# A change to a kernel

A Trainium2 kernel in raw Bass. Each change is traced through the code before it is run; then its result is given, and at the end why.

## The inputs

The reference program's inputs, by name, type and shape:

~~~text
L0_attn_x: float32 [4, 512, 128]
L0_attn_norm_w: float32 [128]
L0_attn_Wq: float32 [128, 128]
L0_attn_Wk: float32 [128, 128]
L0_attn_Wv: float32 [128, 128]
L0_attn_Wbeta: float32 [8, 128]
L0_attn_bbeta: float32 [8]
L0_attn_Wig: float32 [8, 128]
L0_attn_big: float32 [8]
L0_attn_Wog: float32 [8, 128]
L0_attn_bog: float32 [8]
L0_attn_Wout: float32 [128, 128]
L0_attn_bout: float32 [128]
L0_ffn_weight: float32 [128, 128]
L0_ffn_aux_weight1: float32 [128, 128]
L0_ffn_aux_weight2: float32 [128, 128]
L0_ffn_bias: float32 [128]
L1_attn_weight: float32 [2048, 128]
L1_ffn_router_w: float32 [128, 8]
L1_ffn_router_b: float32 [8]
L1_ffn_w1: float32 [8, 128, 512]
L1_ffn_b1: float32 [8, 512]
L1_ffn_w2: float32 [8, 512, 128]
L1_ffn_b2: float32 [8, 128]
L1_ffn_game_emb: float32 [8, 128]
L2_attn_w_qkv: float32 [128, 384]
L2_attn_wo: float32 [128, 128]
L2_attn_lambda_q1: float32 [8]
L2_attn_lambda_q2: float32 [8]
L2_attn_lambda_k1: float32 [8]
L2_attn_lambda_k2: float32 [8]
L2_attn_norm_w: float32 [16, 8]
L2_ffn_router_w: float32 [8, 128]
L2_ffn_w1: float32 [8, 128, 512]
L2_ffn_w2: float32 [8, 512, 128]
L3_attn_Wq: float32 [128, 128]
L3_attn_Wk: float32 [128, 128]
L3_attn_Wv: float32 [128, 128]
L3_attn_norm_w: float32 [8, 16]
L3_attn_Wo: float32 [128, 128]
L3_attn_bo: float32 [128]
L3_attn_diff_weight: float32 []
L3_ffn_gate_w: float32 [128, 8]
L3_ffn_w1: float32 [8, 128, 64]
L3_ffn_w2: float32 [8, 64, 128]
L3_ffn_w3: float32 [8, 128, 64]
~~~

## The kernel

This version passes the check below. Parts that the changes do not touch are left out, as marked.

~~~python
from contextlib import ExitStack
import numpy as np
import concourse.bass as bass
from concourse import mybir
F32 = mybir.dt.float32
I32 = mybir.dt.int32
U32 = mybir.dt.uint32
BF16 = mybir.dt.bfloat16
ALU = mybir.AluOpType
ACT = mybir.ActivationFunctionType
AX = mybir.AxisListType.X
P = 128
B, L, C = 4, 512, 128
NT = B * L // P
TB = L // P
# ... lines 16 to 24 left out
FIXED = {k: 16 + E * E + P + k * NT + 1 + 2 * n for k, n in SLOT_TILES.items()}
# ... lines 26 to 28 left out
        self.sem = ctx.enter_context(nc.semaphore(name))
        self.start = 0
    def at(self, n):
        return n + self.start
# ... lines 33 to 35 left out
    def passed(self, n):
        self.start += n
class Chain:
    def __init__(self, eng, signal, base=0):
        self.eng, self.counted, self.base, self.n = eng, signal, base, 0
# ... lines 41 to 55 left out
    half = DH0 // 2
# ... lines 57 to 91 left out
class Kernel:
    def __init__(self, nc, ctx, a, out):
# ... lines 94 to 97 left out
        sb = self.sb
        self.X = sb("X", [P, NT, C])
        self.N = sb("N", [P, NT, C])
        self.nT = sb("nT", [P, NT * P])
# ... lines 102 to 106 left out
        self.psum = ctx.enter_context(nc.psum_tensor("psum", [P, 8, 512], F32))
        self.banks = [self.psum[:, i, :] for i in range(8)]
# ... lines 109 to 123 left out
        self.fixed = self.semaphore_of("da_fixed")
# ... lines 125 to 138 left out
    def sb(self, name, shape, dt=F32, ctx=None):
        return (ctx or self.ctx).enter_context(self.nc.sbuf_tensor(name, shape, dt))
# ... lines 141 to 228 left out
        S = self.norm
# ... lines 230 to 235 left out
        S = self.norm
# ... lines 237 to 241 left out
        S = self.norm
# ... lines 243 to 249 left out
        if kind not in self.parts:
# ... lines 251 to 271 left out
        S, banks = self.ahead, self.banks
# ... lines 273 to 293 left out
        S = self.ahead
# ... lines 295 to 301 left out
        S, rs = self.norm, self.rs
# ... lines 303 to 308 left out
        S, rs = self.norm, self.rs
# ... lines 310 to 317 left out
        S = self.norm
# ... lines 319 to 322 left out
        S, rs = self.norm, self.rs
# ... lines 324 to 337 left out
        S, rs = self.norm, self.rs
# ... lines 339 to 343 left out
        S = self.norm
# ... lines 345 to 352 left out
    def norm_turn(self, pe, b):
        S = self.norm
        self.norm_rows_done(pe, b)
        for j in range(TB):
            last = pe.transpose(self.banks[b][:, j * P:(j + 1) * P], self.N[:, b * TB + j, :], self.ident[:])
        last.then_inc(S["turned"].sem, 1)
    def norm_rows_done(self, eng, b):
        S = self.norm
# ... lines 361 to 363 left out
    def norm_ready(self, pe, b):
        pe.wait_ge(self.norm["ready"].sem, self.norm["ready"].at(b + 1))
    def norm_passed(self):
        S = self.norm
# ... lines 368 to 393 left out
        w, banks, X = self.f0w, self.banks, self.X
# ... lines 395 to 479 left out
    def gla(self):
        nc, a, X, nT, banks, psum = self.nc, self.a, self.X, self.nT, self.banks, self.psum
        stage = ExitStack()
        def sb(name, shape, dt=F32):
            return self.sb(f"g_{name}", shape, dt, stage)
# ... lines 485 to 489 left out
        WA, NWC, GB, WO, BO, COS, SIN, UPTO, AFTER, FUT, HM, BM, QUART, HR = self.gla_w.values()
# ... lines 491 to 525 left out
        written = self.semaphore_of("da_written0")
# ... lines 527 to 530 left out
        S = {n: self.semaphore_of(f"gla_{n}") for n in names + loop_names}
# ... lines 532 to 536 left out
                sp.wait_ge(S["split"].sem, 1)
# ... lines 538 to 611 left out
                dve.tensor_tensor(CP[:, 2], CR[:, 0], CP[:, 1], ALU.subtract).then_inc(S["split"].sem, 1)
# ... lines 613 to 654 left out
                def spread(it):
                    need(pool, "qkTc", it, 1)
                    pool.tensor_tensor(QX[:, it.p], QKT[:, it.p, 0:P].unsqueeze(1).broadcast_to([P, 4, P]),
                                       QUART[:].unsqueeze(2).broadcast_to([P, 4, P]), ALU.mult
                                       ).then_inc(S["expand"].sem, 1)
                    need(pool, "eft", it, 1)
                    pool.tensor_tensor(QE[:, it.p], QKT[:, it.p, 0:P], EFT[:, it.p], ALU.mult
                                       ).then_inc(S["grown"].sem, 1)
# ... lines 663 to 846 left out
    def moe(self, kind, half):
        nc, a, X, N, nT, rt, banks = self.nc, self.a, self.X, self.N, self.nT, self.rt, self.banks
        one, K = kind == 1, kind
# ... lines 850 to 854 left out
        IN_FLIGHT, OUT_FLIGHT = 6, 4
        stage = ExitStack()
        def sb(name, shape, dt=F32):
            return self.scratch(f"m_{name}", shape, dt, stage)
        fixed = sb("fixed", [P, FIXED[kind]])
# ... lines 860 to 896 left out
        aux = []
# ... lines 898 to 918 left out
        S = {n: self.semaphore_of(f"moe_{n}") for n in names}
# ... lines 920 to 922 left out
        gathered = [self.semaphore_of(f"moe_gathered{i}") for i in range(IN_FLIGHT)]
        scattered = [self.semaphore_of(f"moe_scattered{i}") for i in range(OUT_FLIGHT)]
        back = [self.semaphore_of(f"batch_in{b}") for b in range(B)]
        at = 0
# ... lines 927 to 939 left out
        with nc.Block() as block:
# ... lines 941 to 1042 left out
                pe.wait_ge(S["placed"].sem, S["placed"].at(1))
                for m in range(M):
                    pe.wait_ge(S["spread"].sem, S["spread"].at(m + 1))
                    last = pe.matmul(banks[2][:, 0:2 * R], OHS[:, m, :], RHS[:, m].rearrange("p a r -> p (a r)"),
                                     start=(m == 0), stop=(m == M - 1))
                last.then_inc(S["inverted"].sem, 1)
# ... lines 1049 to 1132 left out
            def _(dve):
# ... lines 1134 to 1191 left out
                                      ).then_inc(S["spread"].sem, 1)
                dve.wait_ge(S["inverted"].sem, S["inverted"].at(1))
# ... lines 1194 to 1229 left out
                def xt(r):
# ... lines 1231 to 1233 left out
                    src = turn_at(r)
# ... lines 1235 to 1319 left out
    def ffn3(self):
        nc, X, nT, cw, rt, rs, banks = self.nc, self.X, self.nT, self.cw, self.rt, self.rs, self.banks
# ... lines 1322 to 1337 left out
        S = {n: self.semaphore_of(f"f3_{n}") for n in "cols ct parts expand z tanh h".split()}
        S |= {n: self.semaphore_of(f"moe_{n}") for n in ("spread", "constants")}
# ... lines 1340 to 1345 left out
        with nc.Block() as block:
# ... lines 1347 to 1386 left out
                        pe.wait_ge(S["spread"].sem, S["spread"].at(u - 1))
# ... lines 1388 to 1424 left out
            def _(act):
# ... lines 1426 to 1438 left out
                def spread(u):
                    act.wait_ge(S["expand"].sem, S["expand"].at(u + 1))
                    if u >= 2:
                        act.wait_ge(S["z"].sem, S["z"].at(u - 1))
                    act.activation(CX[:, u % 2, :], banks[u % 2], ACT.Copy).then_inc(S["spread"].sem, 1)
# ... lines 1444 to 1502 left out
                    dve.wait_ge(S["spread"].sem, S["spread"].at(u + 1))
# ... lines 1504 to 1558 left out
    def diff_attention(self, kind):
        nc, a, X, N, nT, psum, banks = self.nc, self.a, self.X, self.N, self.nT, self.psum, self.banks
        width, dims = {2: (32, 4), 3: (64, 8)}[kind]
        slots = P // width
# ... lines 1563 to 1566 left out
        DV = 2 * dims
# ... lines 1568 to 1570 left out
        per_bg = per_b // GROUP
        copies = (((0, (0, 1, 2)), (1, (3, 5)), (2, (4,))), ((0, (2, 3, 4)), (1, (1, 5)), (2, (0,))))
# ... lines 1573 to 1579 stand in the diff
        MIX = sb("MIX", [P, 4])
        half_slots = slots // 2
# ... lines 1582 to 1584 left out
        QS = sb("QS", [P, buffers, 8, L], BF16)
        KM = sb("KM", [P, buffers, 8, half_slots, L], BF16)
# ... lines 1587 to 1591 left out
        V = sb("V", [P, NT, C])
        VST = sb("VST", [P, 2, TB, 2, 32])
        OT = sb("OT", [P, L])
        OS = sb("OS", [P, 2, TB, 4 * per_b, W])
# ... lines 1596 to 1601 stand in the diff
        eps = 1e-6 if kind == 2 else float(np.finfo(np.float32).eps)
        ONT = V[:].rearrange("p t c -> p (t c)")
        TUNED = REST[:, 0, :].rearrange("p (t c) -> p t c", c=C)
        aux = [(WQK[:], f"wqk{kind}"), (WV[:], f"wv{kind}"), (WO[:], f"wo{kind}"), (NW[:], f"nw{kind}")]
        BO = None
        if kind == 2:
# ... lines 1608 to 1610 left out
            aux.append((LAM[:].rearrange("p a b -> p (a b)"), "lam"))
        else:
# ... lines 1613 to 1619 stand in the diff
        written = [self.semaphore_of(f"da_written{s}") for s in range(2)]
        stacked = [self.semaphore_of(f"da_stacked{h}") for h in range(4)]
        quarter = self.semaphore_of("da_first_quarter")
        filled = self.semaphore_of("da_filled")
        zeroed = self.semaphore_of("da_zeroed")
        fresh = self.norm["fresh"]
        step, root_in, root, ready, proj, turned, copied = (
            self.semaphore_of(f"out_{n}") for n in "step sqrt_in sqrt_out ready proj turned taken".split())
        fixed = self.fixed
# ... lines 1629 to 1643 left out
        PAIRED = {2: False, 3: False}[kind]
        PW = 2 if PAIRED else 1
        PK = 16 // PW
        PEAKS = 2 if PAIRED else 3
        LEAD = 24 // PW
# ... lines 1649 to 1654 left out
        AT_TAKE_LAST = 7
# ... lines 1656 to 1661 stand in the diff
            return n // GROUP if n >= 0 and n % GROUP == GROUP - 1 else None
# ... lines 1663 to 1675 left out
        def bank_of(u):
            return banks[RING[turn[u] % len(RING)]]
        def peaks_at(p):
            return psum[:, p % PEAKS * PW:p % PEAKS * PW + PW, :]
        def where(n, j):
            b, g = divmod(n, per_b)
            slot = j % slots
            rows = slice(slot // half_slots * 64, slot // half_slots * 64 + 64)
            return rows, b % buffers, g * stacks + j // slots, slot % half_slots
        MAPS = {2: (0, 2, 1, 3), 3: (0, 1, 2, 3)}[kind]
        AT_TURN = (9, 10, 11)
        after = turn[("gather", groups - 1, 0)]
# ... lines 1688 to 1697 left out
        def keep(eng, u):
            b, g = divmod(u, per_bg)
            eng.wait_ge(S["gathered"].sem, S["gathered"].at(u + 1))
            if ACT_KEEPS and b >= 2 and g == 0:
                eng.wait_ge(S["post"].sem, S["post"].at(6 * (b - 2) + 3))
            turned_out = bank_of(("gather", u, 0)).rearrange("p (t j s) -> p t j s", t=TB, j=4)
            for q in range(GROUP):
                at = 4 * (GROUP * g + q)
                rows_out, rows_in = OS[:, b % 2, :, at:at + 4, :], turned_out[:, :, :, 16 * q:16 * q + W]
                if ACT_KEEPS:
                    last = eng.activation(rows_out, rows_in, ACT.Copy)
# ... lines 1709 to 1714 stand in the diff
                done = ("qk_high", "qk_mid", "qk_low")
                load(sp)
                for b in range(B):
# ... lines 1718 to 1728 left out
                    for h in range(2):
                        if b >= buffers:
                            last = (b - buffers) * per_b + (h + 1) * per_b // 2 - 1
                            sp.wait_ge(S["score"].sem, at16("score", last, 15))
                        if b == 0 and h == 1:
                            sp.wait_ge(stacked[0].sem, stacked[0].at(16 * 2 * slots))
                        half = slice(4 * h, 4 * h + 4)
                        for j in range(slots):
                            to = slice(j * width, (j + 1) * width)
                            for s, dst in ((0, QS[to, b % buffers, half, :]), (1, KM[to, b % buffers, half, j % half_slots, :])):
# ... lines 1739 to 1745 stand in the diff
                                sp.dma_start(QS[j * width:(j + 1) * width, 0, 2:4, :],
                                             scratch[0, 0].rearrange("c (d k g) t -> k (c d) g t", k=slots, g=8)[j, :, 2:4, :]
                                             ).then_inc(stacked[0].sem, 16)
                if kind == 2:
                    self.load_f3(sp)
                if self.fetches:
                    sp.wait_ge(S["value"].sem, S["value"].at(items - 1))
# ... lines 1753 to 1755 left out
            def _(pe):
                def bank_free(u):
# ... lines 1758 to 1762 left out
                        pe.wait_ge(S["exp"].sem, at16("exp", user[1], user[2]))
# ... lines 1764 to 1767 left out
                    else:
                        pe.wait_ge(S["qk_rest"].sem, S["qk_rest"].at(2 * user[1] + user[2] + 1))
                def project(b, s, out):
                    pe.matmul(out, WQK[:, s, :], nT[:, b * L:(b + 1) * L], start=True, stop=True
                              ).then_inc(S["qk_proj"].sem, 1)
# ... lines 1773 to 1778 stand in the diff
                    if n and n % (per_b // 2) == 0 and i == 0:
# ... lines 1780 to 1795 stand in the diff
                    bank_free(("place", n, s))
                    out = bank_of(("place", n, s))
                    _, buf, g, _ = where(n, s * slots)
                    pe.matmul(out, self.identb[:], QS[:, buf, g, :], start=True, stop=False)
# ... lines 1800 to 1802 left out
                    last.then_inc(S["placed"].sem, 1)
                def score(n, i):
                    kt, at = divmod(i, 4)
# ... lines 1806 to 1808 left out
                    r, buf, g, m = where(n, MAPS[at])
                    pe.matmul(bank_of(("score", n, i)), KM[r, buf, g, m, kt * P:(kt + 1) * P],
                              QM[r, n % 2, MAPS[at] // slots, :], start=True, stop=True).then_inc(S["score"].sem, 1)
                def value(n, c):
                    pe.wait_ge(S["exp"].sem, at16("exp", n, 4 * c + 3))
                    if c == 0:
                        pe.wait_ge(S["vstage"].sem, S["vstage"].at(n + 1))
                        if n and n % GROUP == 0:
                            pe.wait_ge(S["taken"].sem, S["taken"].at(n // GROUP))
                    for j in range(4):
                        last = pe.matmul(banks[4][32 * j:32 * j + 32, :], VST[:, n % 2, c, j // 2, :],
                                         EX[:, n % 2, c, j, :], start=c == 0 and n % GROUP == 0,
                                         stop=c == TB - 1 and ended(n) is not None)
                    if c == TB - 1:
                        last.then_inc(S["value"].sem, 1)
                def gather(u):
                    pe.wait_ge(S["taken"].sem, S["taken"].at(u + 1))
                    bank_free(("gather", u, 0))
                    out = bank_of(("gather", u, 0))
                    for qt in range(TB):
                        last = pe.transpose(out[:, qt * P:(qt + 1) * P], OT[:, qt * P:(qt + 1) * P], self.ident[:])
                    last.then_inc(S["gathered"].sem, 1)
                def vectors(b):
# ... lines 1832 to 1838 stand in the diff
                    if b == 0:
                        pe.wait_ge(S["reduced"].sem, S["reduced"].at(PK * items))
# ... lines 1841 to 1848 left out
                            pe.wait_ge(S["reduced"].sem, S["reduced"].at(PK * items))
# ... lines 1850 to 1860 left out
                self.norm_turn(pe, 0)
                self.norm_turn(pe, 1)
                pe.wait_ge(first.sem, first.at(16))
# ... lines 1864 to 1879 stand in the diff
                    peak(*divmod(p, PK))
                for n in range(items):
                    for i in range(16):
                        for p in range(PK * n + LEAD, min(PK * (n + 1) + LEAD, PK * items)):
# ... lines 1884 to 1933 left out
            def _(act):
                def high(b, s, src):
                    act.wait_ge(S["qk_proj"].sem, S["qk_proj"].at(2 * b + s + 1))
                    if b:
                        act.wait_ge(written[s].sem, written[s].at(16 * len(copies[s]) * b))
                    act.activation(PART[:, s, 0, :], src, ACT.Copy).then_inc(S["qk_high"].sem, 1)
                def mid(b, s):
                    act.wait_ge(S["qk_rest"].sem, S["qk_rest"].at(2 * b + s + 1))
                    act.activation(PART[:, s, 1, :], REST[:, s, :], ACT.Copy).then_inc(S["qk_mid"].sem, 1)
                def exp(n, i):
                    kt, j = divmod(i, 4)
                    if i == 0 and n >= 2:
                        act.wait_ge(S["value"].sem, S["value"].at(n - 1))
                    act.wait_ge(S["score"].sem, at16("score", n, i))
                    act.activation(EX[:, n % 2, kt, MAPS[j], :], bank_of(("score", n, i)), ACT.Exp,
                                   scale=SM_SCALE).then_inc(S["exp"].sem, 1)
                def shift(n, s):
                    act.wait_ge(S["placed"].sem, S["placed"].at(stacks * n + s + 1))
                    if n >= 2:
                        act.wait_ge(S["score"].sem, at16("score", n - 2, 15))
# ... lines 1954 to 1956 left out
                    act.wait_ge(S["value"].sem, S["value"].at(GROUP * (u + 1)))
                    if u:
                        act.wait_ge(S["gathered"].sem, S["gathered"].at(u))
                    act.activation(OT[:], banks[4], ACT.Copy).then_inc(S["taken"].sem, 1)
# ... lines 1961 to 1974 left out
                for s in range(2):
# ... lines 1976 to 2003 stand in the diff
                    for i in range(16):
                        exp(n, i)
# ... lines 2006 to 2035 left out
            def _(dve):
                mixed = Chain(dve, S["mixed"])
                def rest(b, s, src):
                    dve.wait_ge(S["qk_high"].sem, S["qk_high"].at(2 * b + s + 1))
                    if b:
                        dve.wait_ge(S["qk_low"].sem, S["qk_low"].at(2 * b + s - 1))
                    dve.tensor_tensor(REST[:, s, :], src, PART[:, s, 0, :], ALU.subtract
                                      ).then_inc(S["qk_rest"].sem, 1)
                def reduce(n, i):
                    qt, jp = divmod(i, 4 // PW)
                    if i == 0 and n >= 2:
                        dve.wait_ge(S["negated"].sem, S["negated"].at(n - 1))
                    dve.wait_ge(S["peak"].sem, at_peak("peak", n, i))
                    own_maps = MAPS[PW * jp:PW * jp + PW]
                    columns = slice(own_maps[0], own_maps[-1] + 1, max(own_maps[-1] - own_maps[0], 1))
                    dve.tensor_reduce(MAXI[:, n % 2, qt, columns], peaks_at(PK * n + i), AX, ALU.max,
                                      negate=True).then_inc(S["reduced"].sem, 1)
                def post(b, k):
# ... lines 2054 to 2074 left out
                        ins = dve.tensor_tensor(own, on, on, ALU.mult)
                    else:
# ... lines 2077 to 2084 stand in the diff
                                      ).then_inc(S["qk_low"].sem, 1)
                ends = Chain(dve, step)
# ... lines 2087 to 2114 left out
                def seen(b):
                    dve.wait_ge(fresh.sem, fresh.at(b + 1))
# ... lines 2117 to 2123 stand in the diff
                    low(s)
                dve.wait_ge(aload.sem, aload.at(16 * (len(aux) - 1)))
# ... lines 2126 to 2133 stand in the diff
                    dve.tensor_scalar(NW[:], NW[:], 0.2, None, ALU.mult).then_inc(S["weighed"].sem, 1)
                else:
                    mixed.link(dve.tensor_scalar(MIX[:, 1:2], MIX[:, 0:1], -1.0, 1.0, ALU.mult, ALU.add))
                    mixed.link(dve.tensor_scalar(MIX[:, 0:1], MIX[:, 0:1], -1.0, None, ALU.mult))
# ... lines 2138 to 2145 stand in the diff
                            keep(dve, ended(n - 2))
                        for p in range(PK * n + LEAD + i * PK // 8, PK * n + LEAD + (i + 1) * PK // 8):
                            if p < PK * items:
# ... lines 2149 to 2191 left out
            def _(pool):
                def low(b, s):
                    pool.wait_ge(S["qk_mid"].sem, S["qk_mid"].at(2 * b + s + 1))
                    pool.tensor_tensor(PART[:, s, 2, :], REST[:, s, :], PART[:, s, 1, :], ALU.subtract
                                       ).then_inc(S["qk_low"].sem, 1)
                def negate(n):
                    pool.wait_ge(S["reduced"].sem, at_peak("reduced", n, PK - 1))
                    if n:
                        pool.wait_ge(S["placed"].sem, S["placed"].at(stacks * n))
                    nm = NM[:].rearrange("p t (j w) -> p t j w", w=width)
                    pool.tensor_copy(nm[:, :, :, rows], MAXI[:, n % 2]).then_inc(S["high_neg"].sem, 1)
                    pool.wait_ge(S["high_neg"].sem, S["high_neg"].at(n + 1))
                    pool.tensor_tensor(nm[:, :, :, rows + 1], MAXI[:, n % 2], nm[:, :, :, rows], ALU.subtract
                                       ).then_inc(S["negated"].sem, 1)
                def values(n):
# ... lines 2207 to 2211 left out
                    src = V[:, b * TB:(b + 1) * TB, g * 2 * DV:(g + 1) * 2 * DV]
# ... lines 2213 to 2234 left out
                def tune(b):
                    s = slice(b * TB, (b + 1) * TB)
                    to = TUNED if b + 1 == B else ON[:, s, :]
# ... lines 2238 to 2240 left out
                def bias(b):
                    s = slice(b * TB, (b + 1) * TB)
# ... lines 2243 to 2248 stand in the diff
                    if n + 1 < items:
# ... lines 2250 to 2270 left out
        for n in ("qk_proj", "qk_high", "qk_rest", "qk_mid", "qk_low"):
# ... lines 2272 to 2277 stand in the diff
        for n in ("peak", "reduced"):
            S[n].passed(PK * items)
        for n in ("score", "exp"):
# ... lines 2281 to 2316 left out
    def attention1(self):
        nc, a, X, N, nT, psum, banks = self.nc, self.a, self.X, self.N, self.nT, self.psum, self.banks
        slots, width, rows = 2, 64, 48
        per_b = NH1 // slots
        items = B * per_b
        copies = (((0, (0, 1, 2)), (1, (3, 5)), (2, (4,))), ((0, (2, 3, 4)), (1, (1, 5)), (2, (0,))))
# ... lines 2323 to 2329 stand in the diff
        QS = sb("QS", [P, 2, per_b, L], BF16)
        KS = sb("KS", [P, 2, per_b, L], BF16)
# ... lines 2332 to 2341 stand in the diff
        stacked = [self.semaphore_of(f"da_stacked{h}") for h in range(4)]
        quarter = self.semaphore_of("da_first_quarter")
        first = self.first_row
        def load(sp):
            sp.dma_start(ORDER[:], a["order1"]).then_inc(first.sem, 16)
            sp.dma_start(WL[:].rearrange("p h c -> p (h c)"), a["wl1"]).then_inc(aload.sem, 16)
# ... lines 2348 to 2355 left out
        def bank_of(u):
            return banks[turn[u] % 4]
# ... lines 2358 to 2361 left out
        def rows_of(j):
            return slice(j * width, j * width + rows)
        def stack_of(s, b, j, h):
            return pieces_of(s, b, j, slice(4 * h, 4 * h + 4))
        def pieces_of(s, b, j, g):
            return scratch[s, b].rearrange("c (d k g) t -> k (c d) g t", k=slots, g=per_b)[j, :, g, :]
        with nc.Block() as block:
            @block.sync
            def _(sp):
                done = ("qk_high", "qk_mid", "qk_low")
                load(sp)
                for b in range(B):
                    for part in range(3):
                        sp.wait_ge(S[done[part]].sem, S[done[part]].at(b + 1))
                        for s in range(2):
                            for which, at in copies[s]:
                                if which == part:
                                    step = at[1] - at[0] if len(at) > 1 else 1
                                    sp.dma_start(scratch[s, b, at[0]:at[-1] + 1:step].rearrange("c p t -> p c t"),
                                                 PART[:, part].unsqueeze(1).broadcast_to([P, len(at), L])
                                                 ).then_inc(written[s].sem, 16)
                    for s in range(2):
                        sp.wait_ge(written[s].sem, written[s].at(16 * len(copies[s]) * (b + 1)))
                    for h in range(2):
                        if b >= 2:
                            sp.wait_ge(S["score"].sem, at8("score", (b - 2) * per_b + 4 * h + 3, 7))
# ... lines 2388 to 2399 stand in the diff
                                         ).then_inc(stacked[b % 2 * 2 + h].sem, 16)
                            if b or h:
                                sp.dma_start(KS[rows_of(j), b % 2, 4 * h:4 * h + 4, :], stack_of(1, b, j, h)
                                             ).then_inc(stacked[b % 2 * 2 + h].sem, 16)
            @block.tensor
            def _(pe):
                def bank_free(u):
# ... lines 2407 to 2410 left out
                    if user[0] == "score":
                        pe.wait_ge(S["exp"].sem, at8("exp", user[1], user[2]))
# ... lines 2413 to 2424 stand in the diff
                    if i == 0 and n and g % 4 == 0:
                        half = stacked[b % 2 * 2 + g // 4]
# ... lines 2427 to 2433 stand in the diff
                        pe.wait_ge(S["taken"].sem, at2("taken", n - 1, j))
                    pe.wait_ge(S["exp"].sem, at8("exp", n, 7))
                    for kt in range(TB):
                        last = pe.matmul(banks[4 + j], N[:, n // per_b * TB + kt, :], EX[:, n % 2, kt, j, :],
                                         start=kt == 0, stop=kt == TB - 1)
                    last.then_inc(S["value"].sem, 1)
                def gather(n, j):
# ... lines 2441 to 2443 left out
                    if n:
                        pe.wait_ge(S["joined"].sem, at2("joined", n - 1, j))
# ... lines 2446 to 2448 left out
                    last.then_inc(S["gathered"].sem, 1)
                self.norm_turn(pe, 0)
                self.norm_turn(pe, 1)
# ... lines 2452 to 2457 stand in the diff
                for i in range(8):
# ... lines 2459 to 2464 stand in the diff
                        u = ("project", (n + 1) // per_b + 1, 0)
# ... lines 2466 to 2472 stand in the diff
                            gather(n, 0)
                gather(items - 1, 1)
                pe.wait_ge(S["exp"].sem, at8("exp", items - 1, 7))
                self.score_ahead(pe)
            @block.scalar
            def _(act):
# ... lines 2479 to 2487 left out
                def exp(n, i):
                    kt, j = divmod(i, slots)
# ... lines 2490 to 2492 left out
                    act.wait_ge(S["score"].sem, at8("score", n, i))
                    act.activation(EX[:, n % 2, kt, j, :], bank_of(("score", n, i)), ACT.Exp, scale=SM_SCALE,
                                   accum_out=SUMS[:, n % 2, j, kt:kt + 1]).then_inc(S["exp"].sem, 1)
# ... lines 2496 to 2498 left out
                self.norm_take(act, 0)
# ... lines 2500 to 2514 stand in the diff
                        u = ("project", n // per_b + 1, 0)
                        if u in turn and n % per_b == AT_SPLIT and i == 3:
                            high(u[1], bank_of(u))
# ... lines 2518 to 2577 left out
            def _(pool):
                for b in range(1, B):
                    pool.wait_ge(S["qk_mid"].sem, S["qk_mid"].at(b + 1))
                    for s in range(2):
# ... lines 2582 to 2587 stand in the diff
            S[n].passed(8 * items)
        for n in ("value", "taken", "gathered", "joined"):
# ... lines 2590 to 2600 left out
        quarter.passed(16 * 2 * slots)
        stage.close()
def token_tiles(x):
# ... lines 2604 to 2609 stand in the diff
    i = {k: np.asarray(v) for k, v in i.items()}
    a = {"x": token_tiles(i["L0_attn_x"])}
# ... lines 2612 to 2623 left out
    for n in (1, 2):
        down = i[f"L{n}_ffn_w2"].reshape(E, IT, P, C).transpose(0, 2, 1, 3).reshape(E, P, IT * C)
        a[f"w_{n}"] = np.concatenate([i[f"L{n}_ffn_w1"], down], axis=2)
    w1, w3 = (i[f"L3_ffn_{w}"].transpose(1, 0, 2).reshape(C, E * H3) for w in ("w1", "w3"))
    a["f3w"] = np.stack([w1, w3], axis=1)
# ... lines 2629 to 2639 stand in the diff
    a["lam"] = everywhere(np.concatenate([i[f"L2_attn_lambda_{n}"] for n in ("q1", "q2", "k1", "k2")]))
# ... lines 2641 to 2658 left out
~~~

## The check

Each version is built for the chip and then run in the instruction-level simulator with its race detector on. The run must end, and the outputs must be finite and agree with the reference within bounds. A version can fail by a data race, a semaphore race, a deadlock, NaN or inf, wrong values, a read of memory that it has not written, or a refusal by the build. The simulator fills memory that was never written with NaN and refuses most reads of bytes that still belong to an earlier tile.

## Change 1, to the kernel above

~~~diff
--- before.py
+++ after.py
@@ -1573,7 +1573,7 @@
         stage = ExitStack()
         def sb(name, shape, dt=F32):
             return self.sb(f"{name}_{kind}", shape, dt, stage)
-        WQK = sb("WQK", [P, 2, P])
+        WQK = sb("WQK", [P, 4, P])
         WV = sb("WV", [P, C])
         WO = sb("WO", [P, C])
         NW = sb("NW", [P, C] if kind == 2 else [P, 1])
@@ -1596,6 +1596,7 @@
         INV = sb("INV", [P, TB, 4 * per_b])
         TMP = sb("TMP", [P, TB, 4 * per_b, DV])
         RM = sb("RM", [P, 3, NT * 16])
+        FIRST = TMP[:].rearrange("p t x d -> p (t x d)").rearrange("p (s l) -> p s l", s=2)
         ON = N
         own = TMP[:].rearrange("p t x d -> p (t x d)")[:, 0:TB * C]
         G = {2: 16, 3: 1}[kind]
@@ -1613,7 +1614,7 @@
             BO = sb("BO", [P, C])
             aux += [(BO[:], "bo"), (MIX[:, 0:1], "dw")]
         scratch = self.parts_of(kind)
-        names = ("qk_proj qk_high qk_rest qk_mid qk_low vproj vready lam_dot peak reduced high_neg negated placed "
+        names = ("first_proj first_copied qk_proj qk_high qk_rest qk_mid qk_low vproj vready lam_dot peak reduced high_neg negated placed "
                  "shifted score exp vstage value taken gathered kept post mixed weighed tuned").split()
         S = {n: self.semaphore_of(f"at_{n}") for n in names}
         aload = self.semaphore_of("stage_load")
@@ -1656,6 +1657,7 @@
         AT_GATHER = {2: 3, 3: 6}[kind]
         AT_KEEP = 4
         AT_PROJECT = (3, 7)
+        AT_VECTORS = (2, 5, 8, 11)
         ACT_KEEPS = kind == 2
         AT_KEEP_ACT = AT_GATHER + 1
         def ended(n):
@@ -1709,6 +1711,8 @@
                 else:
                     last = eng.tensor_copy(rows_out, rows_in)
             last.then_inc(S["kept"].sem, 1)
+        def clear(eng, j):
+            eng.memset(KM[j * width:(j + 1) * width, 0, :, 1 - j % half_slots, :], 0.0).then_inc(zeroed.sem, 1)
         with nc.Block() as block:
             @block.sync
             def _(sp):
@@ -1739,7 +1743,7 @@
                                 src = scratch[s, b].rearrange("c (d k g) t -> k (c d) g t", k=slots, g=8)[j, :, half, :]
                                 if b == 0 and h == 0 and s == 0:
                                     sp.dma_start(dst[:, 0:2], src[:, 0:2]).then_inc(quarter.sem, 16)
-                                elif b or s == 0:
+                                elif b or h or s == 0:
                                     sp.dma_start(dst, src).then_inc(stacked[b % 2 * 2 + h].sem, 16)
                         if b == 0 and h == 0:
                             for j in range(slots):
@@ -1773,6 +1777,10 @@
                 def peak(n, i):
                     qt, jp = divmod(i, 4 // PW)
                     if n == 0 and i == 0:
+                        pe.wait_ge(S["first_copied"].sem, S["first_copied"].at(2))
+                    if n == 0 and i == 2:
+                        self.norm_ready(pe, 2)
+                    if n == 1 and i == 0:
                         pe.wait_ge(quarter.sem, quarter.at(16 * 2 * slots))
                     if n == per_b // 4 and i == 0:
                         pe.wait_ge(stacked[0].sem, stacked[0].at(16 * 2 * slots))
@@ -1780,16 +1788,20 @@
                         b, h = divmod(2 * n // per_b, 2)
                         half = stacked[b % 2 * 2 + h]
                         pe.wait_ge(half.sem, half.at(16 * 2 * slots * (b // 2 + 1)))
-                    if kind == 2 and i == 0 and n == 0:
+                    if kind == 2 and i == 0 and n == 1:
                         pe.wait_ge(zeroed.sem, zeroed.at(slots))
                     if kind == 2 and i == 0 and n == per_b:
                         pe.wait_ge(filled.sem, filled.at(2 + slots))
                     if PK * n + i >= PEAKS:
                         pe.wait_ge(S["reduced"].sem, at_peak("reduced", n, i - PEAKS))
                     for k in range(PW):
-                        r, buf, g, m = where(n, MAPS[PW * jp + k])
-                        last = pe.matmul(peaks_at(PK * n + i)[:, k, :], QS[r, buf, g, qt * P:(qt + 1) * P], KM[r, buf, g, m, :],
-                                         start=True, stop=True)
+                        j = MAPS[PW * jp + k]
+                        r, buf, g, m = where(n, j)
+                        q, keys = QS[r, buf, g, qt * P:(qt + 1) * P], KM[r, buf, g, m, :]
+                        if n == 0:
+                            r = slice(32 * j, 32 * j + 32)
+                            q, keys = FIRST[r, 0, qt * P:(qt + 1) * P], FIRST[r, 1, :]
+                        last = pe.matmul(peaks_at(PK * n + i)[:, k, :], q, keys, start=True, stop=True)
                     last.then_inc(S["peak"].sem, 1)
                 def place(n, s):
                     pe.wait_ge(S["negated"].sem, S["negated"].at(n + 1))
@@ -1832,7 +1844,7 @@
                     self.norm_ready(pe, b)
                     for j in range(TB):
                         t = b * TB + j
-                        last = pe.matmul(banks[b][:, j * P:(j + 1) * P], nT[:, t * P:(t + 1) * P], WV[:],
+                        last = pe.matmul(banks[4 + b][:, j * P:(j + 1) * P], nT[:, t * P:(t + 1) * P], WV[:],
                                          start=True, stop=True)
                     last.then_inc(S["vproj"].sem, 1)
                 def turn_rows(b):
@@ -1864,16 +1876,21 @@
                 self.norm_ready(pe, 0)
                 for s in range(2):
                     project(0, s, banks[6 + s])
-                pe.wait_ge(aload.sem, aload.at(16 * (len(aux) - 1)))
-                for b in range(B):
-                    vectors(b)
-                    if b + 2 < B:
-                        self.norm_turn(pe, b + 2)
+                for s in range(2):
+                    pe.matmul(banks[4 + s], WQK[:, 2 + s, :], nT[:, 0:L], start=True, stop=True
+                              ).then_inc(S["first_proj"].sem, 1)
+                for b in range(2, B):
+                    self.norm_turn(pe, b)
+                for p in range(LEAD - PEAKS):
+                    peak(*divmod(p, PK))
+                    if p in AT_VECTORS:
+                        if p == AT_VECTORS[0]:
+                            pe.wait_ge(aload.sem, aload.at(16 * (len(aux) - 1)))
+                            pe.wait_ge(S["qk_rest"].sem, S["qk_rest"].at(2))
+                        vectors(AT_VECTORS.index(p))
                 pe.wait_ge(S["vready"].sem, S["vready"].at(B))
                 pe.wait_ge(filled.sem, filled.at(2))
-                for p in range(LEAD - PEAKS):
-                    peak(*divmod(p, PK))
-                pe.wait_ge(S["qk_rest"].sem, S["qk_rest"].at(2))
+                pe.wait_ge(quarter.sem, quarter.at(16 * 2 * slots))
                 for s in range(stacks):
                     place(0, s)
                 for p in range(LEAD - PEAKS, LEAD):
@@ -1976,28 +1993,27 @@
                     high(0, s, banks[6 + s])
                 for s in range(2):
                     mid(0, s)
+                for s in range(2):
+                    act.wait_ge(S["first_proj"].sem, S["first_proj"].at(s + 1))
+                    act.activation(FIRST[:, s, :], banks[4 + s], ACT.Copy).then_inc(S["first_copied"].sem, 1)
                 for b in range(2, B):
                     self.norm_take(act, b)
+                for s in range(2):
+                    act.wait_ge(written[s].sem, written[s].at(16 * len(copies[s])))
+                act.wait_ge(fixed.sem, fixed.at(32 * B))
+                def ask_keys(half, signal):
+                    for j in range(slots):
+                        src = scratch[1, 0].rearrange("c (d k g) t -> k (c d) g t", k=slots, g=8)[j, :, half, :]
+                        act.dma_start(KM[j * width:(j + 1) * width, 0, half, j % half_slots, :], src).then_inc(signal.sem, 16)
+                ask_keys(slice(0, 2), quarter)
+                ask_keys(slice(2, 4), stacked[0])
                 for b in range(B):
                     act.wait_ge(S["vproj"].sem, S["vproj"].at(b + 1))
-                    act.activation(V[:, b * TB:(b + 1) * TB, :].rearrange("p t c -> p (t c)"), banks[b], ACT.Copy
+                    act.activation(V[:, b * TB:(b + 1) * TB, :].rearrange("p t c -> p (t c)"), banks[4 + b], ACT.Copy
                                    ).then_inc(S["vready"].sem, 1)
                 if kind == 2:
                     act.wait_ge(S["lam_dot"].sem, S["lam_dot"].at(1))
                     act.activation(LD[:], LD[:], ACT.Exp).then_inc(S["lam_dot"].sem, 1)
-                for s in range(2):
-                    act.wait_ge(written[s].sem, written[s].at(16 * len(copies[s])))
-                act.wait_ge(fixed.sem, fixed.at(32 * B))
-                for j in range(slots):
-                    src = scratch[1, 0].rearrange("c (d k g) t -> k (c d) g t", k=slots, g=8)[j, :, 0:2, :]
-                    act.dma_start(KM[j * width:(j + 1) * width, 0, 0:2, j % half_slots, :], src).then_inc(quarter.sem, 16)
-                for h in range(2):
-                    if h == 1:
-                        act.wait_ge(stacked[0].sem, stacked[0].at(16 * 2 * slots))
-                    for j in range(slots):
-                        to, half = slice(j * width, (j + 1) * width), slice(4 * h if h else 2, 4 * h + 4)
-                        src = scratch[1, 0].rearrange("c (d k g) t -> k (c d) g t", k=slots, g=8)[j, :, half, :]
-                        act.dma_start(KM[to, 0, half, j % half_slots, :], src).then_inc(stacked[h].sem, 16)
                 for s in range(stacks):
                     shift(0, s)
                 for n in range(items):
@@ -2077,8 +2093,6 @@
                         ins = dve.tensor_reduce(RM[:, 0, b * TB * G:(b + 1) * TB * G],
                                                 own.rearrange("p (x w) -> p x w", w=C // G), AX, ALU.add)
                     ins.then_inc(S["post"].sem, 1)
-                def clear(j):
-                    dve.memset(KM[j * width:(j + 1) * width, 0, :, 1 - j % half_slots, :], 0.0).then_inc(zeroed.sem, 1)
                 def low(s):
                     dve.wait_ge(S["qk_mid"].sem, S["qk_mid"].at(s + 1))
                     dve.tensor_tensor(PART[:, s, 2, :], REST[:, s, :], PART[:, s, 1, :], ALU.subtract
@@ -2117,7 +2131,7 @@
                     self.moments(dve, b)
                 self.norm_rows(dve)
                 if kind == 2:
-                    clear(0)
+                    clear(dve, 0)
                 for s in range(2):
                     rest(0, s, banks[6 + s])
                 for s in range(2):
@@ -2126,8 +2140,9 @@
                 if kind == 2:
                     mixed.link(dve.tensor_tensor(LSC[:], LAM[:, 0:2], LAM[:, 2:4], ALU.mult))
                     dve.tensor_reduce(LD[:], LSC[:], AX, ALU.add).then_inc(S["lam_dot"].sem, 1)
-                    for j in range(1, slots):
-                        clear(j)
+                for p in range(LEAD):
+                    reduce(*divmod(p, PK))
+                if kind == 2:
                     dve.wait_ge(S["lam_dot"].sem, S["lam_dot"].at(2))
                     mixed.link(dve.tensor_tensor(MIX[:, 2:3], LD[:, 1:2], LD[:, 0:1], ALU.subtract))
                     mixed.link(dve.tensor_scalar(MIX[:, 0:1], MIX[:, 2:3], -0.8, None, ALU.add))
@@ -2138,8 +2153,6 @@
                     self.norm_rows_done(dve, B - 1)
                     dve.tensor_scalar(WO[:], WO[:], NW[:, 0:1], None, ALU.mult)
                     dve.tensor_scalar(BO[:], BO[:], MIX[:, 1:2], None, ALU.mult).then_inc(S["weighed"].sem, 1)
-                for p in range(LEAD):
-                    reduce(*divmod(p, PK))
                 for n in range(items):
                     for i in range(8):
                         if not ACT_KEEPS and i == AT_KEEP and ended(n - 2) is not None:
@@ -2243,6 +2256,10 @@
                     pool.wait_ge(S["weighed"].sem, S["weighed"].at(1))
                     pool.tensor_tensor(X[:, s, :], X[:, s, :], BO[:].unsqueeze(1).broadcast_to([P, TB, C]), ALU.add
                                        ).then_inc(S["tuned"].sem, 1)
+                if kind == 2:
+                    for j in range(1, slots):
+                        clear(pool, j)
+                    pool.wait_ge(zeroed.sem, zeroed.at(slots))
                 fill(pool)
                 negate(0)
                 for n in range(items):
@@ -2272,6 +2289,8 @@
             S[n].passed(2 * B)
         for n in ("vproj", "vready"):
             S[n].passed(B)
+        for n in ("first_proj", "first_copied"):
+            S[n].passed(2)
         if kind == 2:
             S["lam_dot"].passed(2)
         S["mixed"].passed(3 if kind == 2 else 2)
@@ -2323,7 +2342,7 @@
         stage = ExitStack()
         def sb(name, shape, dt=F32):
             return self.sb(f"{name}_1", shape, dt, stage)
-        ORDER = sb("ORDER", [P, P])
+        ORDER = sb("ORDER", [P, 2, P])
         WL = sb("WL", [P, NH1, P])
         PART = sb("PART", [P, 3, L], BF16)
         REST = sb("REST", [P, L])
@@ -2332,10 +2351,11 @@
         EX = self.BIG[:, E * 2 * HI:].rearrange("p (n t j l) -> p n t j l", n=2, t=TB, j=slots)
         self.held[1] = None
         OT = sb("OT", [P, slots, L])
+        FIRST = OT[:, 1, :]
         SUMS = sb("SUMS", [P, 2, slots, TB])
         INV = sb("INV", [P, 2, slots, TB])
         scratch = nc.dram_tensor("parts1", (2, B, 6, P, L), BF16).ap()
-        names = "qk_proj qk_high qk_rest qk_mid qk_low score exp value taken gathered joined inverted".split()
+        names = "first_proj first_copied qk_proj qk_high qk_rest qk_mid qk_low score exp value taken gathered joined inverted".split()
         S = {n: self.semaphore_of(f"at_{n}") for n in names}
         aload = self.semaphore_of("stage_load")
         written = [self.semaphore_of(f"da_written{s}") for s in range(2)]
@@ -2388,12 +2408,11 @@
                         if b == 0 and h == 1:
                             sp.wait_ge(stacked[0].sem, stacked[0].at(16 * 2 * slots))
                         if b == 0 and h == 0:
-                            for j in range(slots):
-                                sp.dma_start(QS[rows_of(j), 0, 0:2, :], pieces_of(0, 0, j, slice(0, 2))
-                                             ).then_inc(quarter.sem, 16)
-                            for j in range(slots):
-                                sp.dma_start(QS[rows_of(j), 0, 2:4, :], pieces_of(0, 0, j, slice(2, 4))
-                                             ).then_inc(stacked[0].sem, 16)
+                            for piece, signal in ((slice(0, 2), quarter), (slice(2, 4), stacked[0])):
+                                for s, stack in ((0, QS), (1, KS)):
+                                    for j in range(slots):
+                                        sp.dma_start(stack[rows_of(j), 0, piece, :], pieces_of(s, 0, j, piece)
+                                                     ).then_inc(signal.sem, 16)
                             continue
                         for j in range(slots):
                             sp.dma_start(QS[rows_of(j), b % 2, 4 * h:4 * h + 4, :], stack_of(0, b, j, h)
@@ -2413,12 +2432,14 @@
                     else:
                         pe.wait_ge(S["qk_rest"].sem, S["qk_rest"].at(user[1] + 1))
                 def project(b, out):
-                    pe.matmul(out, ORDER[:], nT[:, b * L:(b + 1) * L], start=True, stop=True
+                    pe.matmul(out, ORDER[:, 0, :], nT[:, b * L:(b + 1) * L], start=True, stop=True
                               ).then_inc(S["qk_proj"].sem, 1)
                 def score(n, i):
                     kt, j = divmod(i, slots)
                     b, g = divmod(n, per_b)
                     if i == 0 and n == 0:
+                        pe.wait_ge(S["first_copied"].sem, S["first_copied"].at(1))
+                    if i == 0 and n == 1:
                         pe.wait_ge(quarter.sem, quarter.at(16 * 2 * slots))
                     if i == 0 and n == 2:
                         pe.wait_ge(stacked[0].sem, stacked[0].at(16 * 2 * slots))
@@ -2427,7 +2448,11 @@
                         pe.wait_ge(half.sem, half.at(16 * 2 * slots * (b // 2 + 1)))
                     bank_free(("score", n, i))
                     r = rows_of(j)
-                    pe.matmul(bank_of(("score", n, i)), KS[r, b % 2, g, kt * P:(kt + 1) * P], QS[r, b % 2, g, :],
+                    keys, q = KS[r, b % 2, g, kt * P:(kt + 1) * P], QS[r, b % 2, g, :]
+                    if n == 0:
+                        r = slice(32 * j, 32 * j + 32)
+                        keys, q = FIRST[r, kt * P:(kt + 1) * P], FIRST[r, :]
+                    pe.matmul(bank_of(("score", n, i)), keys, q,
                               start=True, stop=True).then_inc(S["score"].sem, 1)
                 def value(n, j):
                     if n:
@@ -2452,6 +2477,7 @@
                 pe.wait_ge(first.sem, first.at(16))
                 self.norm_ready(pe, 0)
                 project(0, banks[4])
+                pe.matmul(banks[5], ORDER[:, 1, :], nT[:, 0:L], start=True, stop=True).then_inc(S["first_proj"].sem, 1)
                 for b in range(2, B):
                     self.norm_turn(pe, b)
                 self.norm_ready(pe, B - 1)
@@ -2459,6 +2485,8 @@
                     score(0, i)
                 for n in range(items):
                     for j in range(slots):
+                        if n == 0 and j == 0:
+                            value(n, j)
                         for i in range(4 * j, 4 * j + 4):
                             if n + 1 < items:
                                 score(n + 1, i)
@@ -2466,7 +2494,8 @@
                         if j == 0 and u in turn and (n + 1) % per_b == AT_SPLIT:
                             bank_free(u)
                             project(u[1], bank_of(u))
-                        value(n, j)
+                        if n or j:
+                            value(n, j)
                         if j == 0 and n:
                             gather(n - 1, 1)
                         if j == 1:
@@ -2500,15 +2529,11 @@
                 high(0, banks[4])
                 self.norm_take(act, 1)
                 mid(0)
+                act.wait_ge(S["first_proj"].sem, S["first_proj"].at(1))
+                act.activation(FIRST, banks[5], ACT.Copy).then_inc(S["first_copied"].sem, 1)
                 for b in range(2, B):
                     self.norm_take(act, b)
                 act.preload_act_table(ACT.Exp)
-                for s in range(2):
-                    act.wait_ge(written[s].sem, written[s].at(16 * len(copies[s])))
-                for j in range(slots):
-                    act.dma_start(KS[rows_of(j), 0, 0:2, :], pieces_of(1, 0, j, slice(0, 2))).then_inc(quarter.sem, 16)
-                for j in range(slots):
-                    act.dma_start(KS[rows_of(j), 0, 2:4, :], pieces_of(1, 0, j, slice(2, 4))).then_inc(stacked[0].sem, 16)
                 for n in range(items):
                     for i in range(8):
                         exp(n, i)
@@ -2582,6 +2607,8 @@
                         pool.wait_ge(written[s].sem, written[s].at(16 * len(copies[s]) * b))
                     pool.tensor_tensor(PART[:, 2, :], REST[:], PART[:, 1, :], ALU.subtract
                                        ).then_inc(S["qk_low"].sem, 1)
+        for n in ("first_proj", "first_copied"):
+            S[n].passed(1)
         for n in ("qk_proj", "qk_high", "qk_rest", "qk_mid", "qk_low"):
             S[n].passed(B)
         for n in ("score", "exp"):
@@ -2604,6 +2631,11 @@
     return np.ascontiguousarray(np.asarray(x).reshape(NT, P, C).transpose(1, 0, 2))
 def spread(w, slots, dims):
     return w.reshape(C, 8, slots, dims).transpose(0, 3, 2, 1).reshape(C, C)
+def first_maps(w, maps, dims):
+    out = np.zeros((C, P), np.float32)
+    for j in range(maps):
+        out[:, 32 * j:32 * j + dims] = w[:, j * dims:(j + 1) * dims]
+    return out
 def everywhere(v):
     return np.ascontiguousarray(np.broadcast_to(np.asarray(v).reshape(1, -1), (P, np.asarray(v).size)))
 def layout(i):
@@ -2629,11 +2661,12 @@
     a["f3d"] = i["L3_ffn_w2"].reshape(IT, P, C).transpose(1, 0, 2)
     a["router3"] = i["L3_ffn_gate_w"]
     eye = np.eye(C, dtype=np.float32)
-    a["order1"] = spread(eye, 2, 8)
+    a["order1"] = np.stack([spread(eye, 2, 8), first_maps(eye, 2, 8)], axis=1)
     a["wl1"] = i["L1_attn_weight"].reshape(NH1, C, C).transpose(1, 0, 2).reshape(C, NH1 * C)
     qkv = i["L2_attn_w_qkv"]
-    a["wqk2"] = np.stack([spread(qkv[:, 0:C], 4, 4), spread(qkv[:, C:2 * C], 4, 4)], axis=1)
-    a["wqk3"] = np.stack([spread(i["L3_attn_Wq"].T, 2, 8), spread(i["L3_attn_Wk"].T, 2, 8)], axis=1)
+    q2, k2, q3, k3 = qkv[:, 0:C], qkv[:, C:2 * C], i["L3_attn_Wq"].T, i["L3_attn_Wk"].T
+    a["wqk2"] = np.stack([spread(q2, 4, 4), spread(k2, 4, 4), first_maps(q2, 4, 4), first_maps(k2, 4, 4)], axis=1)
+    a["wqk3"] = np.stack([spread(q3, 2, 8), spread(k3, 2, 8), first_maps(q3, 4, 8), first_maps(k3, 4, 8)], axis=1)
     a["wv2"], a["wv3"] = qkv[:, 2 * C:], i["L3_attn_Wv"].T
     a["wo2"], a["wo3"] = i["L2_attn_wo"], i["L3_attn_Wo"].T
     a["nw2"], a["nw3"] = everywhere(i["L2_attn_norm_w"]), i["L3_attn_norm_w"].reshape(C, 1)
~~~

### Trace

1. Hunks in order.
- `WQK` becomes [P,4,P]. `FIRST` is a [P,2,512] view of `TMP`.
- New semaphores are `first_proj` and `first_copied`. `AT_VECTORS` is (2,5,8,11). `clear` takes an engine.
- SP loads `KM` for b=0, h=1.
- `peak` for n=0 reads `FIRST`, and its waits move to n=1. `vectors` moves to banks 4 to 7.
- PE does first projections into banks 4 and 5, both late turns, then peaks mixed with vectors.
- ACT copies `FIRST` and asks for keys before copying V.
- DVE runs the 24 lead reduces before the mixing work. Pool clears slots 1 to 3.
- Attention 1 gets `ORDER` [P,2,P], `FIRST` in `OT[:,1]`, key loads on SP, scores of item 0 from `FIRST`, and an early `value(0,0)`.
- The host adds `first_maps` and stacks its results.

2. Shapes. Kind 2 has dims 4, DV 8 and four maps per item, so per_b is 8 and `TMP` holds 4·32·8 = 1024 words. Kind 3 has DV 16 and per_b 4, so 4·16·16 = 1024. Both equal 2·512, so the view fits. `WQK[:]` matches the four-way stack, and `ORDER[:]` the two-way one.

3. Does item 0 use the right heads? `spread` indexes head as group·slots + slot. With n=0, `where` gives group j//slots and slot j%slots, hence head j for both kinds. `first_maps` puts head j at columns 32j onward and zeros elsewhere, so all 32 rows of each slice are written and the padding contributes 0. Attention 1 uses heads 0 and 1 for item 0, at rows 0 and 32. The content agrees.

4. Are the 32-row operands legal? They start at 0, 32, 64 and 96, which the Trainium skill's TensorE page lists as row tile starts. Both operands are fp32. Its PSUM page warns that different row tiles must not write one bank at once. Consecutive peaks use p%3, so banks 0, 1, 2, and from p=3 each waits for the reduce of p-3. Attention 1 rotates four banks and waits for `exp` before reuse. No two such tiles share a bank in flight.

5. PSUM bank life in the other stages. The first projections write 4 and 5; ACT copies them, and `peak(0,0)` waits for `first_copied` 2. `vectors(0)` to `vectors(3)` then write 4 to 7 at p=2,5,8,11; before the first, PE waits for `qk_rest` 2. Each `rest` follows its `high`, so banks 6 and 7 have no reader left. Peak 2 writes bank 2, and `norm_ready(pe, 2)` comes just before it. Bank 1 was taken by ACT ahead of its FIRST copies: the printed loop covers only b=2,3, and takes 0 and 1 are in omitted lines. No printed access leaves those banks exposed. Later places come after `vready` reaches 4.

6. Semaphore totals, kind 2 with slots 4. `quarter`: SP adds 4·16 for queries, ACT 4·16 for keys, total 128 = 16·2·slots. `stacked[0]`: SP's 2:4 queries give 64 and `ask_keys(slice(2, 4), stacked[0])` gives 64, total 128. `stacked[1]`: SP issues both s values for h=1, 128 again. Kind 3 halves all of these, as does its wait. Nothing is short.

7. Does SP read scratch for h=1 without ACT's `fixed` wait? SP first waits for `stacked[0]` at its full count. Half of that comes from ACT DMAs issued after `fixed.at(32 * B)`. The order carries over.

8. Peaks 16 to 20 now precede PE's `filled` wait. Do they read unfilled bytes? Peak(1,0) waits for `quarter`, which covers groups 0 and 1. In kind 3 per_b//4 is 1, so it also waits for `stacked[0]`, covering groups 2 and 3. In kind 2 it waits for `zeroed` 4. The KM and QS row slices are whole `width` rows filled by DMA, the other half-slot by `clear`. The body of `fill` is left out; the printed writers cover all bytes that these peaks read.

9. `clear` on Pool. Slots 1 to 3 write the opposite half-slot from the DMA destination, so they do not overlap the loads. DVE gives one increment and Pool three; Pool waits for 4 before `fill`. GpSimd accesses SBUF here, not PSUM.

10. Can the lead deadlock? DVE reaches its reduces after `low` and `aload`. ACT's FIRST copies need the PE projections, and stand behind `mid`, which needs DVE's `rest`; its takes 2 and 3 need turns PE issued before any peak. ACT then waits for `written`, fed by SP from high, mid and low, all before the reduces. Key loads release p=16. PE after p=20 waits for `vready`, given by ACT once `vproj` rises. `place(0)` needs `negated` 1, hence reduced 16, which DVE has by then. Peaks 21 to 23 follow and free DVE for `lam_dot` 2, raised by ACT after the V copies. The chain ends.

11. Overwriting `FIRST`. Pool's `weigh` writes `TMP`, the same bytes, after a wait for DVE's `post`, which DVE issues after it has waited for the item-0 peaks that read them. In attention 1, `OT[:,1]` is rewritten on taking `value(0,1)`, which PE issues after every score of item 0; the TensorE page has matmuls complete in program order. Both overwrites are ordered.

12. Attention 1 counts. `quarter` receives 2 stacks · 2 slots · 16 = 64 and `stacked[0]` the same, equal to 16·2·slots. The first is waited at n=1, the second at n=2. Early `value(0,0)` waits for exp(0,7) and writes bank 4; ACT's exps come after `mid(0)`, which needs the rest that read bank 4. Bank 5 is written by `value(0,1)` after `first_copied`. Value order stays (0,0), (0,1).

13. End accounting: `passed(2)` in the diff stages and `passed(1)` in attention 1 match the increments on both new semaphores. SBUF grows by 1 KiB or 512 B per partition; the total cannot be formed.

14. Forecast: a pass. The riskiest access is the reuse of banks 4 to 7 for V amid the first peaks, closed by the `qk_rest` 2 wait together with `first_copied` 2. What remains open is in omitted lines: the order of early norm takes, and `fill`.

Verdict before the run: it passes the check (chance of passing: 77 in 100).

### Result

The version passed the check. It also gave the right result on a Trainium2 chip.

## Why change 1 passed

A near version failed with a data race:

~~~text
RaceCondition: Serialization hazard (Pool instruction with Q7 core 0 writing SBUF partitions 32-47 then Pool instruction with Q7 core 2 writing SBUF partitions 32-47): the earlier instruction is Pool instruction #244 and engine Pool is only synchronized with Pool instructions through #243 when the current instruction issues; two Q7 cores both reading, or both writing, the same 16 SBUF partitions at the same time can corrupt data and hang the Pool engine (seen on trn2 hardware). Make the Pool engine wait for the earlier instruction's completion before it issues the current one.
Earlier instruction:
[cut]
~~~

From that version to this one:

~~~diff
--- before.py
+++ after.py
@@ -2260,4 +2260,5 @@
                     for j in range(1, slots):
                         clear(pool, j)
+                    pool.wait_ge(zeroed.sem, zeroed.at(slots))
                 fill(pool)
                 negate(0)
~~~

The easiest place to break is the move of `clear` to Pool. Kind 2 has `width` 32, so `clear(pool, j)` for j = 1, 2, 3 starts at partitions 32, 64 and 96. Q7 cores are counted from the operand's start partition, so the first clear has core 0 write 32-47. A Pool instruction that starts at partition 0 has core 2 write those partitions. Program order alone does not separate them: the Trainium skill's GPSIMD page says that consecutive Pool instructions are not a barrier between cores.

The line that orders them is `pool.wait_ge(zeroed.sem, zeroed.at(slots))`. With one increment from DVE and three from Pool, reaching 4 means that all the clears have completed.

The near version differs by that line alone. Its message gives core 0, then core 2, writing 32-47, with Pool synchronized only through #243 when #244 still counts. #244 is likely `clear(pool, 1)`. The later instruction is likely in `fill(pool)`; its body is left out and the message is cut. The rule comes from the message and is real on trn2. The three clears cover disjoint partitions, so they need no wait among themselves.

PE's wait for `zeroed` guards its own reads and does not order Pool's `fill` after the clears.

The trace in hindsight. The forecast was right. Step 9 was the deciding place: it counted one DVE and three Pool increments and quoted the wait for 4 before `fill`, but tested only overlap with the loads and legality. It did not ask which Q7 core writes which partitions, so the hazard was closed without being seen. Step 14 named the reuse of banks 4 to 7 as the riskiest access; the near run shows another.

Step 5 rested on left-out norm takes, step 8 on the body of `fill`, step 11 on the left-out `weigh` and calls of `post` (the waits for the item-0 peaks are printed, in `reduce`) and on the left-out take in attention 1, and step 12 on the wait inside attention 1's `mid`. The pass settles for the checker the open doubts on the early takes and `fill`, and the unformed space total of step 13.

To carry over. When work is moved onto Pool with operands that start at a partition other than 0, work out the Q7 cores from each start and check that a wait or an explicit drain on Pool covers the earlier instruction before a later one reaches the same 16 partitions through another core, where both read or both write them.
